# A change to a kernel

A Trainium2 kernel in raw Bass. Each change is traced through the code before it is run; then its result is given, and at the end why.

## The inputs

From the reference program:

~~~python
kernel_name = 'mk_cond_resid_d4_seqx_r8_8e6844'
~~~

The reference program's inputs, by name, type and shape:

~~~text
x: float32 [8, 128, 512]
itok_B_6_15: int32 [8]
itok_B_0_23: int32 [8]
condB_codebook: float32 [8]
itok_Bx16_0_63: int32 [8, 16]
itok_B_207_1644: int32 [8]
L0_cond_base_weight: float32 [512, 512]
L0_cond_base_bias: float32 [512]
L0_cond_lora_A_w: float32 [32, 16, 512]
L0_cond_lora_B_w: float32 [32, 512, 16]
L1_cond_W: float32 [512, 512]
L1_cond_b: float32 [512]
L1_cond_lora_As: float32 [32, 512, 16]
L1_cond_lora_Bs: float32 [32, 16, 512]
L2_cond_weight: float32 [512, 512]
L2_cond_scale_log: float32 [512, 4, 1]
L2_cond_lora_A: float32 [64, 512]
L2_cond_lora_B: float32 [512, 64]
L3_cond_Wq: float32 [4096, 512]
L3_cond_Wk: float32 [1024, 512]
L3_cond_Wv: float32 [1024, 512]
L3_cond_Wo: float32 [512, 4096]
L3_cond_q_norm_w: float32 [128]
L3_cond_k_norm_w: float32 [128]
L3_cond_k_cache: float32 [64, 32, 8, 128]
L3_cond_v_cache: float32 [64, 32, 8, 128]
~~~

## The kernel

This version passes the check below. Parts that the changes do not touch are left out, as marked.

~~~python
import math
from contextlib import ExitStack
import numpy as np
import concourse.bass as bass
from concourse import mybir
F32 = mybir.dt.float32
F32R = mybir.dt.float32r
I32 = mybir.dt.int32
ACT = mybir.ActivationFunctionType
ALU = mybir.AluOpType
AX = mybir.AxisListType
P = 128
B, T, DM = 8, 128, 512
C = DM // P
TOK = B * T
HALF = TOK // 2
# ... lines 17 to 20 left out
HQ, HK, D = 32, 8, 128
# ... lines 22 to 25 left out
KEYS = L + T
# ... lines 27 to 34 left out
NEG = -1e30
HD = D // 2
TWO_PI = 2.0 * math.pi
PI_1 = 6.28125
PI_2 = float(np.float32(round((TWO_PI - PI_1) * 2**21) / 2**21))
PI_3 = float(np.float32(TWO_PI - PI_1 - PI_2))
MAGIC = 1.5 * 2.0**23
PI_LOW = 3.1415925
def program(nc, x_t, ids0, ids1, codebook, table, lens, w0_t, b0, a0, bm0, w1_t, b1, a1, bm1,
            w2, scale_log, lora_a, lora_b_t, w_units, qw, kw, pages, inv_freq, out):
    with ExitStack() as ctx:
        def sb(name, shape, dt=F32):
            return ctx.enter_context(nc.sbuf_tensor(name, shape, dt))
        def sem(name):
            return ctx.enter_context(nc.semaphore(name))
        x_parts = nc.dram_tensor("x_parts", [B, P, 2, C, T], F32, kind="Internal").ap()
        rope_tabs = nc.dram_tensor("rope_tabs", [B, P, 4, D], F32, kind="Internal").ap()
        mask_rows = nc.dram_tensor("mask_rows", [B, L], F32, kind="Internal").ap()
        kv_batch = nc.dram_tensor("kv_batch", [B, NPP, D, 2, PROW], F32, kind="Internal").ap()
        ident = sb("ident", [P, P])
        w_first = sb("w_first", [P, WCOLS])
        acc = sb("acc", [P, B, DM])
        x_unit = sb("x_unit", [P, 2, C, T], F32R)
        tabs_u = sb("tabs_u", [P, 4, D])
        mask_u = sb("mask_u", [P, KEYS])
        k_raw = sb("k_raw", [P, L])
# ... lines 61 to 67 stand in the diff
                      scale_log, lora_a, lora_b_t, w_units, qw, kw, pages, table, inv_freq)
        attention(nc, x_parts, rope_tabs, mask_rows, kv_batch, ident, w_first, acc, unit_bufs, loaded, sent, w_units, out)
def linear_layers(nc, x_parts, rope_tabs, mask_rows, kv_batch, ident, w_first, acc, unit_bufs, loaded, sent, x_t, ids0, ids1,
                  codebook, lens, w0_t, b0, a0, bm0, w1_t, b1, a1, bm1, w2, scale_log,
                  lora_a, lora_b_t, w_units, qw, kw, pages, table, inv_freq):
    with ExitStack() as ctx:
        def sb(name, shape, dt=F32):
            return ctx.enter_context(nc.sbuf_tensor(name, shape, dt))
        def sem(name):
# ... lines 77 to 83 stand in the diff
        ids = sb("ids", [1, 2 * B], I32)
        x_unit, tabs_u, mask_u, k_raw, v_raw = unit_bufs
        a_raw = acc[:, 0:2, :]
        bm_raw = acc[:, 2:4, :]
        w2n = acc[:, 4:4 + C, :]
        ah, al = sb("ah", [P, 2, C, P], F32R), sb("al", [P, 2, C, P], F32R)
        bh, bl = sb("bh", [P, 2, DM], F32R), sb("bl", [P, 2, DM], F32R)
        own = sb("own", [P, B, T])
        hid = sb("hid", [P, 2, HALF])
        hidh, hidl = sb("hidh", [P, 2, HALF], F32R), sb("hidl", [P, 2, HALF], F32R)
        bias = sb("bias", [P, 2, C])
        la, lbt = sb("la", [R2, DM]), sb("lbt", [R2, DM])
        slog, scale, rscale = (sb(n, [P, C * GROUPS]) for n in ("slog", "scale", "rscale"))
        euler = sb("euler", [P, C * GROUPS])
        cb_raw, cb = sb("cb_raw", [P, NCODE]), sb("cb", [P, NCODE])
        cb_max, cb_inv, thr = sb("cb_max", [P, 1]), sb("cb_inv", [P, 1]), sb("thr", [P, NCODE])
        delta = sb("delta", [P, C, DM])
        chosen = sb("chosen", [P, 6, DM])
        qa, qb_, qc, qd, qe, qf = (chosen[:, n, :] for n in range(6))
        lens_i, lens_f = sb("lens_i", [P, B], I32), sb("lens_f", [P, B])
        tok_i, tok_f = sb("tok_i", [P, 1], I32), sb("tok_f", [P, 1])
        key_i, key_f = sb("key_i", [B, L], I32), sb("key_f", [B, L])
        pos = sb("pos", [P, B])
        invf = sb("invf", [P, HD])
# ... lines 108 to 114 stand in the diff
        pm = [ctx.enter_context(nc.psum_tensor(f"pm{i}", [P, DM], F32)) for i in range(2)]
        ld_table = sem("ld_table")
        ld_ids, ld_w0, ld_w1, ld_w2n = sem("ld_ids"), sem("ld_w0"), sem("ld_w1"), sem("ld_w2n")
        ld_x = [sem("ld_x0"), sem("ld_x1")]
        ld_adapt = [sem("ld_adapt0"), sem("ld_adapt1")]
        ld_w2, ld_small, ld_head = sem("ld_w2"), sem("ld_small"), sem("ld_head")
        consts = sem("consts")
        pool_step = sem("pool_step")
        hi_done, lo_done = sem("hi_done"), sem("lo_done")
        hid_hi, hid_lo = sem("hid_hi"), sem("hid_lo")
        misc_done = sem("misc_done")
        misc_free = [sem("misc_free0"), sem("misc_free1")]
        chunk_done = sem("chunk_done")
        resid = sem("resid")
        xh_new, xl_new = sem("xh_new"), sem("xl_new")
        dve_step = sem("dve_step")
# ... lines 131 to 149 stand in the diff
        block = ctx.enter_context(nc.Block())
        def gather(eng, first, last, name):
            rows = kv_batch.rearrange("b g d s n -> (b g) (d s n)")
            with eng.Fori(first, last) as n:
                page = eng.value_load(page_ids[0:1, bass.ds(n, 1)], min_val=0, max_val=PAGES - 1)
                eng.dma_start(rows[n], pages[page]).then_inc(sent[name], 16)
        def adapter_loads(eng, layer, first, last):
            a, bm = ((a0, bm0), (a1, bm1))[layer]
            for b in range(first, last):
                s = eng.value_load(ids[0:1, layer * B + b:layer * B + b + 1], min_val=0, max_val=31)
                rows = slice(b * R, (b + 1) * R)
                eng.dma_start(a_raw[rows, layer, :], a[s]).then_inc(ld_adapt[layer], 16)
                eng.dma_start(bm_raw[rows, layer, :], bm[s]).then_inc(ld_adapt[layer], 16)
        @block.sync
        def _(sp):
            sp.dma_start(ids[:, 0:B], ids0).then_inc(ld_ids, 16)
            sp.dma_start(ids[:, B:2 * B], ids1).then_inc(ld_ids, 16)
            sp.dma_start(page_ids[:, :], table).then_inc(ld_table, 16)
# ... lines 168 to 178 stand in the diff
            adapter_loads(sp, 1, 0, B)
            sp.wait_ge(lo_done, LO["W0"])
            sp.dma_start(w_raw[:, :, :], w1_t.rearrange("(c p) o -> p c o", p=P)).then_inc(ld_w1, 16)
            sp.wait_ge(ld_table, 16)
            gather(sp, 0, GATHER_SP, "pages_sp")
            for j in range(B):
                sp.dma_start(w_first[:, j * WCHUNK:(j + 1) * WCHUNK], w_units[j]).then_inc(ld_head, 16)
            sp.wait_ge(mask_done, 1)
# ... lines 187 to 212 stand in the diff
        def _(pool):
            pool.memset(ident[:, :], 0.0).then_inc(pool_step, 1)
            pool.memset(own[:, :, :], 1.0).then_inc(pool_step, 1)
            pool.memset(euler[:, :], math.e).then_inc(pool_step, 1)
            pool.wait_ge(pool_step, 3)
            pool.affine_select(out=ident[:, :], in_=ident[:, :], compare_op=ALU.not_equal, fill=1.0,
                               base=0, pattern=[[-1, P]], channel_multiplier=1).then_inc(consts, 1)
            pool.affine_select(out=own[:, :, :], in_=own[:, :, :], compare_op=ALU.is_ge, fill=0.0,
                               base=0, pattern=[[-R, B], [0, T]], channel_multiplier=1).then_inc(pool_step, 1)
            pool.wait_ge(pool_step, 4)
            pool.affine_select(out=own[:, :, :], in_=own[:, :, :], compare_op=ALU.is_ge, fill=0.0,
                               base=R - 1, pattern=[[R, B], [0, T]], channel_multiplier=-1).then_inc(consts, 1)
            pool.dma_start(slog[:, :], scale_log).then_inc(ld_small, 16)
            pool.dma_start(cb_raw[:, :], codebook.partition_broadcast(P)).then_inc(ld_small, 16)
            pool.dma_start(lens_i[:, :], lens.partition_broadcast(P)).then_inc(ld_small, 16)
            pool.dma_start(len_row_i[:, :], lens.rearrange("o b -> b o")).then_inc(ld_small, 16)
            pool.dma_start(invf[:, :], inv_freq.partition_broadcast(P)).then_inc(ld_small, 16)
            pool.dma_start(bias[:, 0, :], b0).then_inc(ld_small, 16)
            pool.dma_start(bias[:, 1, :], b1).then_inc(ld_small, 16)
            pool.dma_start(nw[:, 0, :, :].rearrange("p h d -> p (h d)"), qw.partition_broadcast(P)).then_inc(ld_small, 16)
            pool.dma_start(nw[:, 1, :, :].rearrange("p h d -> p (h d)"), kw.partition_broadcast(P)).then_inc(ld_small, 16)
            pool.iota(tok_i[:, :], pattern=[[0, 1]], base=0, channel_multiplier=1).then_inc(consts, 1)
            pool.iota(key_i[:, :], pattern=[[1, L]], base=0, channel_multiplier=0).then_inc(consts, 1)
            pool.wait_ge(ld_small, 16 * SMALL)
            pool.tensor_tensor(scale[:, :], euler[:, :], slog[:, :], ALU.pow).then_inc(consts, 1)
            def by_group(t):
                return t.rearrange("p (g i) -> p g i", g=GROUPS)
            for k in range(C):
                m = JOB[f"D{k}"]
                if k == 0:
                    pool.wait_ge(ld_w2n, 16)
                    pool.wait_ge(codes_done, 1)
                pool.wait_ge(misc_free[m % 2], m // 2 + 1)
                pool.tensor_tensor(w2n[:, k, :], w2n[:, k, :], delta[:, k, :], ALU.add).then_inc(pool_step, 1)
                pool.wait_ge(pool_step, 5 + k)
                per_group = rscale[:, k * GROUPS:(k + 1) * GROUPS].unsqueeze(2).broadcast_to([P, GROUPS, DM // GROUPS])
                pool.tensor_tensor(by_group(w2n[:, k, :]), by_group(w2n[:, k, :]), per_group, ALU.mult)\
                    .then_inc(normed, 1)
            pool.wait_ge(ld_table, 16)
            gather(pool, GATHER_SP, B * NPP, "pages_pool")
        @block.scalar
        def _(act):
            def copy(dst, src, **kw):
                return act.activation(dst, src, ACT.Copy, **kw)
            def adapters_high(layer):
                m = JOB[f"TA{layer}"]
                act.wait_ge(misc_done, m + 1)
# ... lines 260 to 276 stand in the diff
                m = JOB[f"H{g}"]
                act.wait_ge(misc_free[m % 2], m // 2 + 1)
                if g >= 2:
                    act.wait_ge(chunk_done, 4 * (g - 1))
                copy(hidh[:, g % 2, :], hid[:, g % 2, :]).then_inc(hid_hi, 1)
            def split_hi(g):
                act.wait_ge(chunk_done, 4 * (g + 1))
                for c in range(C):
                    act.wait_ge(resid, 4 * g + c + 1)
                    copy(xh[:, c, half(g)], xt[:, c, half(g)]).then_inc(xh_new, 1)
            def split_hi_2():
                for g, o in sorted(ORDER2):
                    act.wait_ge(chunk_done, place(g, C - 1) + 1)
                    act.wait_ge(resid, place(g, o) + 1)
                    copy(xh[:, o, half(g)], xt[:, o, half(g)]).then_inc(xh_new, 1)
            def weff_high(k):
                m = JOB[f"WT{k}"]
# ... lines 294 to 310 stand in the diff
            weff_high(3)
            act.wait_ge(trig_in, 1)
            act.activation(sinv[:, :, :], ang[:, :, :], ACT.Sin).then_inc(trig_out, 1)
            act.wait_ge(trig_in, 2)
            act.activation(cosv[:, :, :], turn[:, :, :], ACT.Sin).then_inc(trig_out, 1)
            split_hi_2()
            for b in range(B):
                m = JOB[f"ROWS{b}"]
                act.wait_ge(misc_done, m + 1)
                copy(acc[:, b, :], pm[m % 2][:, :]).then_inc(rows_done, 1)
        @block.tensor
        def _(pe):
            pe.wait_ge(consts, 1)
            def misc(name):
                m = JOB[name]
                if m >= 2:
                    pe.wait_ge(misc_free[m % 2], m // 2)
                return pm[m % 2]
            def adapters(layer):
                bank = misc(f"TA{layer}")
                for c in range(C):
                    mm = pe.transpose(bank[:, c * P:(c + 1) * P], a_raw[:, layer, c * P:(c + 1) * P], ident[:, :])
                mm.then_inc(misc_done, 1)
            def lora_delta(k):
                bank = misc(f"D{k}")
                pe.matmul(bank[:, :], lbt[:, k * P:(k + 1) * P], la[:, :], start=True, stop=True)\
                    .then_inc(misc_done, 1)
# ... lines 338 to 341 left out
            def hidden(g):
                layer = g // 2
                bank = misc(f"H{g}")
                for c in range(C):
                    mm = three(bank[:, :], ah[:, layer, c, :], al[:, layer, c, :],
                               xh[:, c, half(g)], xl[:, c, half(g)], c == 0, c == C - 1)
                mm.then_inc(misc_done, 1)
            def group(g, chunk=None):
                layer, slot = g // 2, (g // 2) % 2
                def base(o):
                    n = place(g, o)
                    if n >= 6:
                        pe.wait_ge(resid, n - 5)
                    cols = slice(o * P, (o + 1) * P)
                    for c in range(C):
                        mm = three(po[n % 6][:, :], wh[:, slot, c, cols], wl[:, slot, c, cols],
                                   xh[:, c, half(g)], xl[:, c, half(g)], c == 0, layer == 2 and c == C - 1)
                    return mm
                def adapter(o):
                    if o == 0:
                        pe.wait_ge(hid_hi, g + 1)
                        pe.wait_ge(hid_lo, g + 1)
                    cols = slice(o * P, (o + 1) * P)
                    return three(po[(4 * g + o) % 6][:, :], bh[:, layer, cols], bl[:, layer, cols],
                                 hidh[:, g % 2, :], hidl[:, g % 2, :], False, True)
                if chunk is not None:
                    base(chunk).then_inc(chunk_done, 1)
                    return
                for o in range(C):
                    base(o)
                    if o >= 1:
                        adapter(o - 1).then_inc(chunk_done, 1)
                adapter(C - 1).then_inc(chunk_done, 1)
            def weff_ready(k):
                m = JOB[f"WT{k}"]
                pe.wait_ge(weff_hi, k + 1)
                pe.wait_ge(misc_free[m % 2], m // 2 + 1)
            def weff(k):
                pe.wait_ge(weff_done, k + 1)
                bank = misc(f"WT{k}")
                for c in range(C):
                    mm = pe.transpose(bank[:, c * P:(c + 1) * P], delta[:, k, c * P:(c + 1) * P], ident[:, :])
                mm.then_inc(misc_done, 1)
            def adapters_ready(layer):
                m = JOB[f"TA{layer}"]
                pe.wait_ge(hi_done, HI[f"BM{layer}"])
# ... lines 388 to 399 stand in the diff
            group(0)
            pe.wait_ge(ld_adapt[1], 16 * 2 * B)
            adapters(1)
            group(1)
            def parts_ready(g):
                pe.wait_ge(xh_new, C * (g - 1))
                pe.wait_ge(xl_new, C * (g - 1))
# ... lines 407 to 418 stand in the diff
                    if o >= 2:
                        weff(o)
                    weff_ready(o)
                elif o == 0:
                    parts_ready(5)
                group(g, o)
            pe.wait_ge(misc_free[0], 7)
            pe.wait_ge(misc_free[1], 7)
            for b in range(B):
                pe.wait_ge(resid, place(4 + b // 4, C - 1) + 1)
                if b >= 2:
                    pe.wait_ge(rows_done, b - 1)
                bank = pm[JOB[f"ROWS{b}"] % 2]
                for c in range(C):
                    mm = pe.transpose(bank[:, c * P:(c + 1) * P], xt[:, c, b * T:(b + 1) * T], ident[:, :])
                mm.then_inc(misc_done, 1)
        @block.vector
        def _(dve):
            steps = [0]
            def link(ins):
                steps[0] += 1
                ins.then_inc(dve_step, 1)
                dve.wait_ge(dve_step, steps[0])
            def low(dst, src, hi):
                return dve.tensor_tensor(dst, src, hi, ALU.subtract)
            def adapters_low(layer):
                m = JOB[f"TA{layer}"]
                dve.wait_ge(hi_done, HI[f"TA{layer}"])
                low(al[:, layer, :, :].rearrange("p c r -> p (c r)"), pm[m % 2][:, :],
                    ah[:, layer, :, :].rearrange("p c r -> p (c r)")).then_inc(misc_free[m % 2], 1)
                dve.wait_ge(hi_done, HI[f"BM{layer}"])
                low(bl[:, layer, :], bm_raw[:, layer, :], bh[:, layer, :]).then_inc(lo_done, 1)
            def hidden_mask(g):
                m = JOB[f"H{g}"]
                dve.wait_ge(misc_done, m + 1)
                if g == 0:
                    dve.wait_ge(consts, 2)
                dve.scalar_tensor_tensor(
                    out=hid[:, g % 2, :], in0=pm[m % 2][:, :], scalar=float(1 + g // 2),
                    in1=own[:, 4 * (g % 2):4 * (g % 2) + 4, :].rearrange("p b t -> p (b t)"),
                    op0=ALU.mult, op1=ALU.mult).then_inc(misc_free[m % 2], 1)
            def hidden_low(g):
                dve.wait_ge(hid_hi, g + 1)
                low(hidl[:, g % 2, :], hid[:, g % 2, :], hidh[:, g % 2, :]).then_inc(hid_lo, 1)
            def residual_2():
                for n, (g, o) in enumerate(ORDER2):
                    dve.wait_ge(chunk_done, 17 + n)
                    dve.tensor_tensor(xt[:, o, half(g)], po[(16 + n) % 6][:, :], xt[:, o, half(g)], ALU.add)\
# ... lines 467 to 475 stand in the diff
                    n = 4 * g + o
                    dve.wait_ge(chunk_done, n + 1)
                    dve.scalar_tensor_tensor(out=xt[:, o, half(g)], in0=po[n % 6][:, :],
                                             scalar=bias[:, layer, o:o + 1], in1=xt[:, o, half(g)],
                                             op0=ALU.add, op1=ALU.add).then_inc(resid, 1)
                for o in range(C):
                    dve.wait_ge(xh_new, 4 * g + o + 1)
                    low(xl[:, o, half(g)], xt[:, o, half(g)], xh[:, o, half(g)]).then_inc(xl_new, 1)
            def mark(ins):
                steps[0] += 1
                ins.then_inc(dve_step, 1)
                return steps[0]
            def leg(dst, k, t, keep, code):
                return mark(dve.tensor_scalar(dst, w2n[:, k, :], thr[:, t:t + 1], cb[:, code:code + 1],
                                              keep, ALU.mult))
            def mask_by(dst, k, t, keep, after):
                dve.wait_ge(dve_step, after)
                return mark(dve.scalar_tensor_tensor(out=dst, in0=w2n[:, k, :], scalar=thr[:, t:t + 1],
                                                     in1=dst, op0=keep, op1=ALU.mult))
            def join(dst, other, after):
                dve.wait_ge(dve_step, after)
                return mark(dve.tensor_tensor(dst, dst, other, ALU.add))
            def codes_left(k):
                if k == 0:
                    dve.wait_ge(codes_done, 1)
                else:
# ... lines 502 to 514 left out
            def codes_right(k, left, n3):
                scale_k = scale[:, k * GROUPS:(k + 1) * GROUPS].unsqueeze(2).broadcast_to([P, GROUPS, DM // GROUPS])
                leg(qb_, k, 6, ALU.is_le, 6)
                n2 = leg(qd, k, 6, ALU.is_gt, 7)
                n3 = join(qe, qf, n3)
                n2 = join(qb_, qd, n2)
                n3 = mask_by(qe, k, 5, ALU.is_le, n3)
                n2 = mask_by(qb_, k, 5, ALU.is_gt, n2)
                left = mask_by(qa, k, 3, ALU.is_le, left)
                n2 = join(qe, qb_, n2)
                n2 = mask_by(qe, k, 3, ALU.is_gt, n2)
                dve.wait_ge(dve_step, n2)
                link(dve.tensor_tensor(qa, qa, qe, ALU.add))
                link(dve.tensor_tensor(qa, qa, w2n[:, k, :], ALU.subtract))
                link(dve.tensor_tensor(qa, qa, w2n[:, k, :], ALU.add))
                link(dve.tensor_tensor(qa.rearrange("p (g i) -> p g i", g=GROUPS),
                                       qa.rearrange("p (g i) -> p g i", g=GROUPS), scale_k, ALU.mult))
                dve.tensor_tensor(delta[:, k, :], delta[:, k, :], qa, ALU.add).then_inc(weff_done, 1)
            def weff_low(k):
                m = JOB[f"WT{k}"]
                dve.wait_ge(weff_hi, k + 1)
                low(wl[:, 0, :, k * P:(k + 1) * P], pm[m % 2][:, :].rearrange("p (c o) -> p c o", c=C),
                    wh[:, 0, :, k * P:(k + 1) * P]).then_inc(misc_free[m % 2], 1)
# ... lines 538 to 543 left out
                link(dve.tensor_tensor(thr[:, 0:NCODE - 1], cb[:, 0:NCODE - 1], cb[:, 1:NCODE], ALU.add))
                link(dve.tensor_scalar(thr[:, 0:NCODE - 1], thr[:, 0:NCODE - 1], 0.5, None, ALU.mult))
                dve.wait_ge(consts, 5)
                dve.reciprocal(rscale[:, :], scale[:, :]).then_inc(codes_done, 1)
            def angles():
                mark(dve.tensor_copy(lens_f[:, :], lens_i[:, :]))
                mark(dve.tensor_copy(key_f[:, :], key_i[:, :]))
                mark(dve.tensor_copy(len_row[:, :], len_row_i[:, :]))
                link(dve.tensor_copy(tok_f[:, :], tok_i[:, :]))
                dve.tensor_scalar(maskb[:, :], key_f[:, :], len_row[:, 0:1], NEG,
                                  ALU.is_ge, ALU.mult).then_inc(mask_done, 1)
                link(dve.tensor_scalar(pos[:, :], lens_f[:, :], tok_f[:, 0:1], None, ALU.add))
                link(dve.tensor_tensor(ang[:, :, :], invf[:, :].unsqueeze(1).broadcast_to([P, B, HD]),
                                       pos[:, :].unsqueeze(2).broadcast_to([P, B, HD]), ALU.mult))
                link(dve.tensor_scalar(turn[:, :, :], ang[:, :, :], 1.0 / TWO_PI, MAGIC, ALU.mult, ALU.add))
                link(dve.tensor_scalar(turn[:, :, :], turn[:, :, :], MAGIC, None, ALU.subtract))
                for part in (PI_1, PI_2, PI_3):
                    link(dve.scalar_tensor_tensor(out=ang[:, :, :], in0=turn[:, :, :], scalar=-part,
                                                  in1=ang[:, :, :], op0=ALU.mult, op1=ALU.add))
                link(dve.tensor_scalar(ang[:, :, :], ang[:, :, :], PI_LOW, -PI_LOW, ALU.min, ALU.max))
                dve.tensor_scalar(turn[:, :, :], ang[:, :, :], -1.0, None, ALU.mult).then_inc(trig_in, 1)
                dve.wait_ge(trig_in, 1)
                link(dve.tensor_tensor(turn[:, :, :], turn[:, :, :], ang[:, :, :], ALU.max))
                dve.tensor_scalar(turn[:, :, :], turn[:, :, :], -1.0, math.pi / 2, ALU.mult, ALU.add)\
                    .then_inc(trig_in, 1)
            def rope_tables():
                dve.tensor_scalar(nws[:, :, 0, :], nw[:, :, 1, :], -1.0, None, ALU.mult)
# ... lines 571 to 596 stand in the diff
            part = codes_left(0)
            residual(0)
            adapters_low(1)
            codes_right(0, *part)
# ... lines 601 to 616 stand in the diff
            weff_low(3)
            residual_2()
def load_x(sp, u, x_parts, x_unit):
    return sp.dma_start(x_unit[:, :, :, :].rearrange("p s c t -> p (s c t)").bitcast(F32),
                        x_parts[u % B].rearrange("p s c t -> p (s c t)"))
def load_tabs(sp, u, rope_tabs, tabs_u):
    return sp.dma_start(tabs_u[:, :, :], rope_tabs[u % B])
def load_mask(sp, u, mask_rows, mask_u):
    return sp.dma_start(mask_u[:, 0:L], mask_rows[bass.ds(u % B, 1), :].partition_broadcast(P))
def load_keys(sp, u, kv_batch, k_raw):
    keys = kv_batch[u % B, :, :, 0].rearrange("g d (h k) -> h d g k", h=HK)[u // B]
    return sp.dma_start(k_raw[:, :].rearrange("d (g k) -> d g k", g=NPP), keys)
def load_values(sp, u, kv_batch, v_raw):
    rows = kv_batch[u % B].rearrange("g (k q) s (a d) -> (g k) q s a d", q=HK // 2, a=2)
    head = rows[:, u // (2 * B), 1, (u // B) % 2]
    return sp.dma_start(v_raw[:, :, :], head.rearrange("(t p) d -> p t d", p=P))
def attention(nc, x_parts, rope_tabs, mask_rows, kv_batch, ident, w_first, acc, unit_bufs, loaded, sent, w_units, out):
    with ExitStack() as ctx:
        def sb(name, shape, dt=F32):
            return ctx.enter_context(nc.sbuf_tensor(name, shape, dt))
        def sem(name):
            return ctx.enter_context(nc.semaphore(name))
        w_split = sb("w_split", [P, 2, 2 * WCOLS], F32R)
        x_unit, tabs_u, mask_u, k_raw, v_raw = unit_bufs
        w_raw_u = sb("w_raw_u", [P, WCHUNK])
        kh, kl = sb("kh", [P, KEYS], F32R), sb("kl", [P, KEYS], F32R)
# ... lines 643 to 651 left out
        qh, ql = sb("qh", [P, REP * T], F32R), sb("ql", [P, REP * T], F32R)
# ... lines 653 to 655 left out
        ph, pl = sb("ph", [P, KT, REP * T], F32R), sb("pl", [P, KT, REP * T], F32R)
        oh, ol = sb("oh", [P, REP * T], F32R), sb("ol", [P, REP * T], F32R)
# ... lines 658 to 661 left out
        py = ctx.enter_context(nc.psum_tensor("py", [P, DM], F32))
# ... lines 663 to 668 left out
        S = {n: sem(n) for n in names} | loaded
# ... lines 670 to 678 left out
        def _(sp):
            def x_load(u):
                wait(sp, "kv_done", u)
                load_x(sp, u, x_parts, x_unit).then_inc(S["ld_x"], 16)
            def tabs_load(u):
                wait(sp, "q_parts", u)
                wait(sp, "k_roped", u)
                load_tabs(sp, u, rope_tabs, tabs_u).then_inc(S["ld_tabs"], 16)
# ... lines 687 to 789 left out
        def _(act):
            def copy(dst, src, **kw):
                return act.activation(dst, src, ACT.Copy, **kw)
# ... lines 793 to 803 left out
            def k_high(u):
                wait(act, "s_done", REP * u)
                act.wait_ge(S["ld_k"], 16 * (u + 1))
                copy(kh[:, 0:L], k_raw[:, :]).then_inc(S["k_hi"], 1)
            def v_high(u):
                wait(act, "o_done", u)
                act.wait_ge(S["ld_v"], 16 * (u + 1))
                copy(vh[:, 0:L // P, :], v_raw[:, :, :]).then_inc(S["v_hi"], 1)
                wait(act, "kv_done", u + 1)
                copy(vh[:, L // P, :], pkv[:, D:2 * D]).then_inc(S["vnew_hi"], 1)
            def w_high(n):
                wait(act, "kv_done", n)
                act.wait_ge(S["ld_w"], 16 * (n + 1))
                copy(w_split[:, 0, bass.ds(((n + B) % (2 * B)) * WCHUNK, WCHUNK)], w_raw_u[:, :])\
                    .then_inc(S["w_hi"], 1)
            def o_high(u):
                wait(act, "o_done", u + 1)
                wait(act, "wo_done", REP * u)
                copy(oh[:, :], py[:, :]).then_inc(S["o_hi"], 1)
            def softmax(u, h):
                n = REP * u + h + 1
                wait(act, "masked", n)
                copy(shift[:, h:h + 1], mx[:, h:h + 1], scale=q_neg[:, h:h + 1]).then_inc(S["shifted"], 1)
# ... lines 827 to 829 left out
            def p_high(u, n):
                wait(act, "p_turned", KT * u + n + 1)
                copy(ph[:, n, :], sc[:, n % 4, :]).then_inc(S["p_hi"], 1)
            def q_high(u):
                wait(act, "q_turned", u + 1)
                copy(qh[:, :], pq[:, :]).then_inc(S["q_hi"], 1)
            def new_k_high(u):
                wait(act, "k_turned", u + 1)
                copy(kh[:, L:KEYS], px[:, 0:T]).then_inc(S["kt_hi"], 1)
# ... lines 839 to 863 left out
            for lo, hi in W0_PARTS:
                copy(w_split[:, 0, lo:hi], w_first[:, lo:hi]).then_inc(S["w0_hi"], 1)
# ... lines 866 to 879 left out
        def _(pe):
# ... lines 881 to 884 left out
            def project(u, bank, lo, hi):
                off = head_off(u)
                for c in range(C):
# ... lines 888 to 890 left out
                    mm = three(bank, x_unit[:, 0, c, :], x_unit[:, 1, c, :], w_split[:, 0, cols],
                               w_split[:, 1, cols], c == 0, c == C - 1)
                return mm
            def project_q(u):
                pe.wait_ge(S["ld_x"], 16 * (u + 1))
# ... lines 896 to 900 left out
            def turn_q(u):
                pe.wait_ge(S["q_roped"], u + 1)
                for h in range(REP):
                    mm = pe.transpose(pq[:, h * T:(h + 1) * T], qr[:, h, :], ident[:, :])
                mm.then_inc(S["q_turned"], 1)
            def turn_k(u):
                pe.wait_ge(S["k_roped"], u + 1)
                wait(pe, "added", REP * (u - 1))
                pe.transpose(px[:, 0:T], kr[:, :], ident[:, :]).then_inc(S["k_turned"], 1)
            def score(u, h):
# ... lines 911 to 917 left out
                q = slice(h * T, (h + 1) * T)
# ... lines 919 to 923 left out
            def turn_probs(u, n):
# ... lines 925 to 928 left out
                for h in range(REP):
                    mm = pe.transpose(sc[:, n % 4, h * T:(h + 1) * T], probs[:, h, n * P:(n + 1) * P], ident[:, :])
# ... lines 931 to 940 left out
            def output(u, h):
# ... lines 942 to 947 left out
                q = slice(h * T, (h + 1) * T)
# ... lines 949 to 991 left out
        def _(dve):
            def low(dst, src, hi):
                return dve.tensor_tensor(dst, src, hi, ALU.subtract)
# ... lines 995 to 1014 left out
            def rope_k(u):
                dve.wait_ge(S["k_norm"], u + 1)
                for dst, s in ((k1[:, :], 0), (k2[:, 0:HD], 1), (k2[:, HD:D], 2)):
                    src, tab = ((pkv[:, 0:D], tabs_u[:, 2, :]), (pkv[:, HD:D], tabs_u[:, 3, 0:HD]),
                                (pkv[:, 0:HD], tabs_u[:, 3, HD:D]))[s]
                    last = dve.scalar_tensor_tensor(out=dst, in0=src, scalar=k_rstd[:, 0:1], in1=tab,
# ... lines 1021 to 1027 left out
            def o_low(u):
                dve.wait_ge(S["o_hi"], u + 1)
                low(ol[:, :], py[:, :], oh[:, :]).then_inc(S["o_lo"], 1)
            def v_new_low(u):
                dve.wait_ge(S["vnew_hi"], u + 1)
                low(vl[:, L // P, :], pkv[:, D:2 * D], vh[:, L // P, :]).then_inc(S["vnew_lo"], 1)
            def p_low(u, n):
                dve.wait_ge(S["p_hi"], KT * u + n + 1)
                low(pl[:, n, :], sc[:, n % 4, :], ph[:, n, :]).then_inc(S["p_lo"], 1)
            def q_low(u):
                dve.wait_ge(S["q_hi"], u + 1)
                low(ql[:, :], pq[:, :], qh[:, :]).then_inc(S["q_lo"], 1)
            def new_k_low(u):
                dve.wait_ge(S["kt_hi"], u + 1)
                low(kl[:, L:KEYS], px[:, 0:T], kh[:, L:KEYS]).then_inc(S["kt_lo"], 1)
            def add(u, h):
# ... lines 1044 to 1047 left out
                part = acc[:, bass.ds(u % B, 1), :].rearrange("p o n -> p (o n)")
                dve.scalar_tensor_tensor(out=part, in0=out_bank[h % 2][:, :], scalar=inv_total[:, h:h + 1],
                                         in1=part, op0=ALU.mult, op1=ALU.add).then_inc(S["added"], 1)
# ... lines 1051 to 1080 left out
            for n, (lo, hi) in enumerate(W0_PARTS):
                dve.wait_ge(S["w0_hi"], n + 1)
                low(w_split[:, 1, lo:hi], w_first[:, lo:hi], w_split[:, 0, lo:hi]).then_inc(S["w0_lo"], 1)
# ... lines 1084 to 1095 left out
def kernel(x, itok_B_6_15, itok_B_0_23, condB_codebook, itok_Bx16_0_63, itok_B_207_1644,
# ... lines 1097 to 1105 left out
    def by_chunk(bias):
        return np.ascontiguousarray(np.asarray(bias).reshape(C, P).T)
# ... lines 1108 to 1115 left out
    arrays = {
        "x_t": turned(x, 2, 0, 1).reshape(DM, TOK),
# ... lines 1118 to 1122 left out
        "w0_t": turned(L0_cond_base_weight, 1, 0),
# ... lines 1124 to 1145 left out
    out = nc.dram_tensor("out_x", (B, T, DM), F32, kind="ExternalOutput").ap()
# ... lines 1147 to 1149 left out
~~~

## The check

Each version is built for the chip and then run in the instruction-level simulator with its race detector on. The run must end, and the outputs must be finite and agree with the reference within bounds. A version can fail by a data race, a semaphore race, a deadlock, NaN or inf, wrong values, a read of memory that it has not written, or a refusal by the build. The simulator fills memory that was never written with NaN and refuses most reads of bytes that still belong to an earlier tile.

## Change 1, to the kernel above

~~~diff
--- before.py
+++ after.py
@@ -61,7 +61,7 @@
         v_raw = sb("v_raw", [P, L // P, D])
         unit_bufs = (x_unit, tabs_u, mask_u, k_raw, v_raw)
         loaded = {n: sem(n) for n in ("ld_x", "ld_tabs", "ld_mask", "ld_k", "ld_v")}
-        sent = {n: sem(f"sent_{n}") for n in ("x_half0", "x_half1", "tabs0", "tabs1", "mask",
+        sent = {n: sem(f"sent_{n}") for n in ("x_half0", "x_half1", "mask",
                                               "pages_sp", "pages_pool")}
         linear_layers(nc, x_parts, rope_tabs, mask_rows, kv_batch, ident, w_first, acc, unit_bufs, loaded, sent, x_t, ids0,
                       ids1, codebook, lens, w0_t, b0, a0, bm0, w1_t, b1, a1, bm1, w2,
@@ -77,7 +77,8 @@
             return ctx.enter_context(nc.semaphore(name))
         page_ids = sb("page_ids", [1, B * NPP], I32)
         xt = sb("xt", [P, C, TOK])
-        xh, xl = sb("xh", [P, C, TOK], F32R), sb("xl", [P, C, TOK], F32R)
+        parts = sb("parts", [P, 2, C, TOK], F32R)
+        xh, xl = parts[:, 0, :, :], parts[:, 1, :, :]
         w_raw = sb("w_raw", [P, C, DM])
         wh = sb("wh", [P, 2, C, DM], F32R)
         wl = sb("wl", [P, 2, C, DM], F32R)
@@ -108,7 +109,8 @@
         ang, turn, cosv, sinv = (w_raw[:, c, :].rearrange("p (b d) -> p b d", b=B) for c in range(4))
         nw = sb("nw", [P, 2, 2, HD])
         nws = sb("nws", [P, 2, 2, HD])
-        tabs = chosen[:, 0:2, :].rearrange("p s (k d) -> p s k d", k=4)
+        TS = 4
+        tabs = chosen[:, 0:TS, :].rearrange("p s (k d) -> p s k d", k=4)
         len_row_i, len_row = sb("len_row_i", [B, 1], I32), sb("len_row", [B, 1])
         maskb = sb("maskb", [B, L])
         po = [ctx.enter_context(nc.psum_tensor(f"po{i}", [P, DM], F32)) for i in range(6)]
@@ -131,19 +133,19 @@
         weff_done, weff_hi = sem("weff_done"), sem("weff_hi")
         trig_in, trig_out = sem("trig_in"), sem("trig_out")
         codes_done, normed = sem("codes_done"), sem("normed")
-        tabs_done, tabs_sent = sem("tabs_done"), [sent["tabs0"], sent["tabs1"]]
+        tabs_done, tabs_sent = sem("tabs_done"), [sem(f"tabs_sent{t}") for t in range(TS)]
         mask_done = sem("mask_done")
         rows_done = sem("rows_done")
         GR = 6
-        JOB = {n: m for m, n in enumerate(["D0", "D1", "D2", "D3", "TA0", "H0", "H1", "TA1", "H2", "WT0",
-                                           "H3", "WT1", "WT2", "WT3"]
+        JOB = {n: m for m, n in enumerate(["D0", "D1", "TA0", "H0", "D2", "D3", "H1", "TA1", "H2", "H3",
+                                           "WT0", "WT1", "WT2", "WT3"]
                                           + [f"ROWS{b}" for b in range(B)])}
         ORDER2 = [(4, 0), (4, 1), (5, 0), (5, 1), (4, 2), (5, 2), (4, 3), (5, 3)]
         LAYER2_PARTS = [4 * 5, 4 * 6]
         def place(g, o):
             return 4 * g + o if g < 4 else 16 + ORDER2.index((g, o))
-        HI = {n: m + 1 for m, n in enumerate(["W0", "X0", "TA0", "BM0", "X1", "W1", "TA1", "BM1"])}
-        LO = {n: m + 1 for m, n in enumerate(["W0", "X0", "BM0", "X1", "W1", "BM1"])}
+        HI = {n: m + 1 for m, n in enumerate(["X0", "TA0", "BM0", "W0", "X1", "W1", "TA1", "BM1"])}
+        LO = {n: m + 1 for m, n in enumerate(["X0", "BM0", "W0", "X1", "W1", "BM1"])}
         SMALL = 9
         def half(g):
             return slice((g % 2) * HALF, (g % 2 + 1) * HALF)
@@ -168,11 +170,10 @@
             sp.dma_start(la[:, :], lora_a).then_inc(ld_w2, 16)
             sp.dma_start(lbt[:, :], lora_b_t).then_inc(ld_w2, 16)
             for t in range(2):
-                if t == 0:
-                    sp.dma_start(w_raw[:, :, :], w0_t.rearrange("(c p) o -> p c o", p=P)).then_inc(ld_w0, 16)
                 sp.dma_start(xt[:, :, t * HALF:(t + 1) * HALF],
                              x_t[:, t * HALF:(t + 1) * HALF].rearrange("(c p) t -> p c t", p=P)).then_inc(ld_x[t], 16)
                 if t == 0:
+                    sp.dma_start(w_raw[:, :, :], w0_t.rearrange("(c p) o -> p c o", p=P)).then_inc(ld_w0, 16)
                     sp.wait_ge(ld_ids, 32)
                     adapter_loads(sp, 0, B // 2, B)
             sp.dma_start(w2n, w2.rearrange("(k p) i -> p k i", p=P)).then_inc(ld_w2n, 16)
@@ -187,26 +188,26 @@
             sp.dma_start(mask_rows, maskb[:, :]).then_inc(sent["mask"], 16)
             for b in range(B):
                 sp.wait_ge(tabs_done, b + 1)
-                sp.dma_start(rope_tabs[b], tabs[:, b % 2, :, :]).then_inc(tabs_sent[b % 2], 16)
+                sp.dma_start(rope_tabs[b], tabs[:, b % TS, :, :]).then_inc(tabs_sent[b % TS], 16)
             for h in range(2):
                 for b in range(h * B // 2, (h + 1) * B // 2):
                     sp.wait_ge(xh_new, LAYER2_PARTS[h])
                     sp.wait_ge(xl_new, LAYER2_PARTS[h])
-                    for s, part in enumerate((xh, xl)):
-                        sp.dma_start(x_parts[b, :, s], part[:, :, b * T:(b + 1) * T].bitcast(F32))\
+                    for s in range(2):
+                        sp.dma_start(x_parts[b, :, s], parts[:, s, :, b * T:(b + 1) * T].bitcast(F32))\
                             .then_inc(sent[f"x_half{h}"], 16)
                 if h == 0:
                     sp.wait_ge(sent["mask"], 16)
                     load_mask(sp, 0, mask_rows, mask_u).then_inc(loaded["ld_mask"], 16)
                     for t in tabs_sent:
-                        sp.wait_ge(t, 16 * B // 2)
+                        sp.wait_ge(t, 16 * B // TS)
                     load_tabs(sp, 0, rope_tabs, tabs_u).then_inc(loaded["ld_tabs"], 16)
                     sp.wait_ge(sent["pages_sp"], 16 * GATHER_SP)
                     sp.wait_ge(sent["pages_pool"], 16 * (B * NPP - GATHER_SP))
                     load_keys(sp, 0, kv_batch, k_raw).then_inc(loaded["ld_k"], 16)
                     load_values(sp, 0, kv_batch, v_raw).then_inc(loaded["ld_v"], 16)
-            sp.wait_ge(sent["x_half0"], 16 * B)
-            load_x(sp, 0, x_parts, x_unit).then_inc(loaded["ld_x"], 16)
+                    sp.wait_ge(sent["x_half0"], 16 * B)
+                    load_x(sp, 0, x_parts, x_unit).then_inc(loaded["ld_x"], 16)
             sp.wait_ge(ld_head, 16 * B)
             sp.wait_ge(sent["x_half1"], 16 * B)
         @block.gpsimd
@@ -260,17 +261,21 @@
                 copy(ah[:, layer, :, :].rearrange("p c r -> p (c r)"), pm[m % 2][:, :]).then_inc(hi_done, 1)
                 act.wait_ge(ld_adapt[layer], 16 * 2 * B)
                 copy(bh[:, layer, :], bm_raw[:, layer, :]).then_inc(hi_done, 1)
-            act.wait_ge(ld_ids, 32)
-            adapter_loads(act, 0, 0, B // 2)
-            act.wait_ge(ld_w0, 16)
-            copy(wh[:, 0, :, :], w_raw[:, :, :]).then_inc(hi_done, 1)
-            act.wait_ge(ld_x[0], 16)
-            copy(xh[:, :, half(0)], xt[:, :, half(0)]).then_inc(hi_done, 1)
-            for k in range(C):
+            def lora_half(k):
                 m = JOB[f"D{k}"]
                 act.wait_ge(misc_done, m + 1)
                 copy(delta[:, k, :], pm[m % 2][:, :], scale=0.5).then_inc(misc_free[m % 2], 1)
+            act.wait_ge(ld_ids, 32)
+            adapter_loads(act, 0, 0, B // 2)
+            lora_half(0)
+            lora_half(1)
+            act.wait_ge(ld_x[0], 16)
+            copy(xh[:, :, half(0)], xt[:, :, half(0)]).then_inc(hi_done, 1)
             adapters_high(0)
+            act.wait_ge(ld_w0, 16)
+            copy(wh[:, 0, :, :], w_raw[:, :, :]).then_inc(hi_done, 1)
+            lora_half(2)
+            lora_half(3)
             act.wait_ge(ld_x[1], 16)
             copy(xh[:, :, half(1)], xt[:, :, half(1)]).then_inc(hi_done, 1)
             def hidden_hi(g):
@@ -294,17 +299,17 @@
                 act.wait_ge(misc_done, m + 1)
                 copy(wh[:, 0, :, k * P:(k + 1) * P],
                      pm[m % 2][:, :].rearrange("p (c o) -> p c o", c=C)).then_inc(weff_hi, 1)
+            hidden_hi(0)
             act.wait_ge(ld_w1, 16)
             copy(wh[:, 1, :, :], w_raw[:, :, :]).then_inc(hi_done, 1)
-            hidden_hi(0)
             hidden_hi(1)
             split_hi(0)
             adapters_high(1)
             hidden_hi(2)
             split_hi(1)
-            weff_high(0)
             split_hi(2)
             hidden_hi(3)
+            weff_high(0)
             split_hi(3)
             weff_high(1)
             weff_high(2)
@@ -388,12 +393,14 @@
                 pe.wait_ge(lo_done, LO[f"BM{layer}"])
                 pe.wait_ge(misc_free[m % 2], m // 2 + 1)
             pe.wait_ge(ld_w2, 32)
-            for k in range(C):
-                lora_delta(k)
+            lora_delta(0)
+            lora_delta(1)
             pe.wait_ge(ld_adapt[0], 16 * 2 * B)
             adapters(0)
             adapters_ready(0)
             hidden(0)
+            lora_delta(2)
+            lora_delta(3)
             pe.wait_ge(hi_done, HI["X1"])
             pe.wait_ge(lo_done, LO["X1"])
             hidden(1)
@@ -407,12 +414,12 @@
             parts_ready(2)
             adapters_ready(1)
             hidden(2)
-            weff(0)
             group(2)
             parts_ready(3)
             hidden(3)
+            weff(0)
+            group(3)
             weff(1)
-            group(3)
             parts_ready(4)
             for g, o in ORDER2:
                 if g == 4:
@@ -467,9 +474,10 @@
                         .then_inc(resid, 1)
                     if n == 1:
                         rope_tables()
-                for m, (g, o) in enumerate(sorted(ORDER2)):
-                    dve.wait_ge(xh_new, 17 + m)
-                    low(xl[:, o, half(g)], xt[:, o, half(g)], xh[:, o, half(g)]).then_inc(xl_new, 1)
+                    if o == C - 1:
+                        for c in range(C):
+                            dve.wait_ge(xh_new, 4 * g + c + 1)
+                            low(xl[:, c, half(g)], xt[:, c, half(g)], xh[:, c, half(g)]).then_inc(xl_new, 1)
             def residual(g):
                 layer = g // 2
                 for o in range(C):
@@ -571,26 +579,26 @@
                 link(dve.tensor_copy(nws[:, :, 1, :], nw[:, :, 0, :]))
                 dve.wait_ge(trig_out, 2)
                 for b in range(B):
-                    if b >= 2:
-                        dve.wait_ge(tabs_sent[b % 2], 16 * (b // 2))
+                    if b >= TS:
+                        dve.wait_ge(tabs_sent[b % TS], 16 * (b // TS))
                     for trig, w, k in ((cosv, nw, 0), (sinv, nws, 1)):
                         last = dve.tensor_tensor(
-                            tabs[:, b % 2, k::2, :].rearrange("p s (h d) -> p s h d", h=2),
+                            tabs[:, b % TS, k::2, :].rearrange("p s (h d) -> p s h d", h=2),
                             trig[:, b, :].unsqueeze(1).unsqueeze(1).broadcast_to([P, 2, 2, HD]),
                             w[:, :, :, :], ALU.mult)
                     last.then_inc(tabs_done, 1)
-            dve.wait_ge(hi_done, HI["W0"])
-            low(wl[:, 0, :, :], w_raw[:, :, :], wh[:, 0, :, :]).then_inc(lo_done, 1)
             dve.wait_ge(hi_done, HI["X0"])
             low(xl[:, :, half(0)], xt[:, :, half(0)], xh[:, :, half(0)]).then_inc(lo_done, 1)
             adapters_low(0)
+            dve.wait_ge(hi_done, HI["W0"])
+            low(wl[:, 0, :, :], w_raw[:, :, :], wh[:, 0, :, :]).then_inc(lo_done, 1)
             dve.wait_ge(hi_done, HI["X1"])
             low(xl[:, :, half(1)], xt[:, :, half(1)], xh[:, :, half(1)]).then_inc(lo_done, 1)
+            hidden_mask(0)
+            hidden_low(0)
             codes()
             dve.wait_ge(hi_done, HI["W1"])
             low(wl[:, 1, :, :], w_raw[:, :, :], wh[:, 1, :, :]).then_inc(lo_done, 1)
-            hidden_mask(0)
-            hidden_low(0)
             hidden_mask(1)
             hidden_low(1)
             angles()
@@ -601,16 +609,16 @@
             hidden_mask(2)
             hidden_low(2)
             residual(1)
-            weff_low(0)
             part = codes_left(1)
             residual(2)
             hidden_mask(3)
             hidden_low(3)
             codes_right(1, *part)
+            weff_low(0)
             part = codes_left(2)
             residual(3)
+            codes_right(2, *part)
             weff_low(1)
-            codes_right(2, *part)
             part = codes_left(3)
             weff_low(2)
             codes_right(3, *part)
~~~

### Trace

1. The diff, in order.
 - `sent` drops `tabs0`, `tabs1`.
 - `xh`, `xl` become views of one tensor `parts` [P, 2, C, TOK], F32R.
 - `tabs` grows from 2 to TS = 4 slots of `chosen`.
 - `tabs_sent` becomes four local semaphores.
 - `JOB`, `HI`, `LO` are renumbered: `JOB` decides which bank `pm[m % 2]` a job uses and which `misc_free` semaphore frees it.
 - SP: the `w_raw` load goes behind the first `xt` load; the table stores use `b % TS`; `x_parts` stores read `parts`; `load_x` moves into the `h == 0` branch.
 - ACT: `lora_half(k)` replaces the loop, split 0, 1 before `X0` and 2, 3 after `W0`; `hidden_hi(0)` goes before the `W1` copy; `weff_high(0)` moves later.
 - PE: `lora_delta(2)`, `(3)` go behind `hidden(0)`; `weff(0)`, `weff(1)` move later.
 - DVE: `residual_2` makes low parts inside its loop; tables rotate over TS; the `W0` low part goes after `adapters_low(0)`; `hidden_mask(0)` goes before `codes()`; `weff_low` calls move.

2. Names. The only printed users of `tabs0` and `tabs1` were in the `tabs_sent` line, now four `sem(...)` calls. `parts` holds 2·C·TOK = 2·4·1024 fp32 elements, the sum of the old pair, so there is no space growth. The slice `parts[:, 0, :, :]` is [P, C, TOK], the old shape, and its writers still use the names `xh` and `xl`.

3. Table slots. `chosen` is [P, 6, DM]; slots 0 to 3 are `qa` to `qd`. `tabs` is [P, 4, 4, 128], 512 elements a slot. B = 8: b = 0 to 3 write freely, b = 4 waits for `tabs_sent[0] >= 16`, b = 7 for `tabs_sent[3] >= 16`. SP finally waits for 16·8//4 = 32 on each, two stores each. Could a table write hit live `qc` or `qd`? `rope_tables()` runs at n == 1 of `residual_2`, behind `codes_right(3, ...)` on DVE. Its last op reads only `qa` of these, and the links and `n2` waits before it cover the joins. The counts agree.

4. Job numbers. D0 0, D1 1, TA0 2, H0 3, D2 4, D3 5, H1 6, TA1 7, H2 8, H3 9, WT0 10 to WT3 13. PE issues D0, D1, `adapters(0)`, `hidden(0)`, D2, D3, `hidden(1)`, then TA1, H2, H3, WT0, WT1, and so on, so `misc_done` reaches m + 1 in job order. Bank 0 takes D0, TA0, D2, H1, H2, WT0, WT2; bank 1 takes D1, H0, D3, TA1, H3, WT1, WT3. Seven frees each agree with `pe.wait_ge(misc_free[0], 7)`.

5. Numbers of the split steps. `HI`: X0 1, TA0 2, BM0 3, W0 4, X1 5, W1 6, TA1 7, BM1 8. `LO`: X0 1, BM0 2, W0 3, X1 4, W1 5, BM1 6. ACT's copies come as X0, TA0, BM0, W0, X1, W1, and DVE's lows as X0, BM0, W0, X1, W1, so the values match their producers. SP's reuse of `w_raw` waits for `lo_done >= 3`, which is the W0 low; that closes the overwrite.

6. Is every bank of the early jobs freed by something that can run? The first trips:
 - D0 and D1 have m < 2, so PE waits for no free. ACT `lora_half(0)` waits `misc_done >= 1` and raises `misc_free[0]` to 1; `lora_half(1)` raises `misc_free[1]` to 1.
 - ACT copies X0: `hi_done` = 1. DVE makes its low: `lo_done` = 1.
 - PE TA0, m = 2, waits `misc_free[0] >= 1`, met; `misc_done` = 3.
 - ACT `adapters_high(0)`: `hi_done` 2, then 3. DVE `adapters_low(0)`: `misc_free[0]` = 2, `lo_done` = 2.
 - PE `adapters_ready(0)` waits `hi_done >= 3`, `lo_done >= 2`, `misc_free[0] >= 2`: all met. `hidden(0)`, m = 3, waits `misc_free[1] >= 1`, met; `misc_done` = 4.
 - PE D2, m = 4, waits `misc_free[0] >= 2`, met; `misc_done` = 5.
 - ACT copies W0: `hi_done` = 4. DVE makes the W0 low: `lo_done` = 3. ACT `lora_half(2)` waits `misc_done >= 5`, met: `misc_free[0]` = 3.

7. D3. PE `lora_delta(3)` calls `misc("D3")`, m = 5, and runs `pe.wait_ge(misc_free[m % 2], m // 2)`, that is `misc_free[1] >= 2`. The value is 1, from D1. Which line gives the second increment? The next job of bank 1 is H0, m = 3, and its free is in `hidden_mask(0)` on DVE: `.then_inc(misc_free[m % 2], 1)`.

8. When does DVE reach `hidden_mask(0)`? After the W0 low the stream is `dve.wait_ge(hi_done, HI["X1"])`, the X1 low, then `hidden_mask(0)`. The wait is for `hi_done >= 5`; the value is 4. The fifth increment is ACT's `copy(xh[:, :, half(1)], ...).then_inc(hi_done, 1)`.

9. When does ACT reach that copy? Its stream after `lora_half(2)` is `lora_half(3)`, then `act.wait_ge(ld_x[1], 16)`, then the copy. `lora_half(3)` begins with `act.wait_ge(misc_done, m + 1)`, that is `misc_done >= 6`. The value is 5, and the sixth increment is on PE's D3 matmul.

10. The circle: PE at D3 needs `misc_free[1] >= 2` from DVE's `hidden_mask(0)`; DVE needs `hi_done >= 5` from ACT's X1 copy; ACT needs `misc_done >= 6` from PE's D3. Can another increment break it? `misc_free[1]` is raised only by consumers of odd jobs: D1 has done so, H0 is behind DVE's wait, D3's own consumer is ACT's blocked `lora_half(3)`, and TA1 and later are behind PE. `hi_done` is raised only by ACT copies, `misc_done` only by PE. Pool and SP raise none of the three. Each engine has its own instruction stream, as the Trainium skill's architecture overview says, and a stream blocked at a wait does not pass it to reach the later line. The old order had no such ring: D2 and D3 were jobs 2 and 3, freed by `lora_half` alone.

11. Remaining places, briefly. `residual_2` waits `xh_new >= 4*g + c + 1`: g = 4 gives 17 to 20, g = 5 gives 21 to 24. ACT's `split_hi_2` goes through sorted (g, o) and raises it in that order; the g = 4 block follows (4, 3) at n = 6, whose residual is issued before the wait. `load_x` waits for `x_half0` at 16·8 = 128, matching 4 batches of 2 stores. `weff_low(0)` on DVE follows `codes_right(1)`, and WT1 on PE waits for `weff_done >= 2`, which that call raises. These close, but all lie behind the stop.

12. Weighing. The accesses before the stop are ordered by the waits in step 6, and step 10's ring depends on no timing: with every load landed, PE, ACT and DVE stop with `misc_free[1]` = 1, `hi_done` = 4, `misc_done` = 5. The forecast is a hang on every schedule, ahead of anything in later code.

Verdict before the run: it deadlocks (chance of passing: 2 in 100).

### Result

The version deadlocked.

~~~text
DeadlockException: Deadlock detected!
simulate(): machine quiescent with 15 timeline(s) still parked — deadlock:
  Core 0: ACT waits for PE, PE waits for ACT.
  The program has branches, so an instruction said to be still to come may never run.
  Core 0: ACT is stuck at I-498 (Activation, kernel.py:257): misc_done (Sem128) is 5 and must be >= 6. PE I-636 (Matmult, kernel.py:341) would add 1, but PE is stuck at it; 16 more instructions would add to it.
  Core 0: PE is stuck at I-636 (Matmult, kernel.py:341): misc_free1 (Sem130) is 1 and must be >= 2. ACT I-498 (Activation, kernel.py:257) would add 1, but ACT is stuck at it; 5 more instructions would add to it.
  Core 0: DVE is stuck at I-1148 (TensorTensor, 
~~~

## Trying a fix

Step 10 found this ring. ACT's `misc_done` 5 of 6 is `lora_half(3)`; PE's `misc_free1` 1 of 2 is D3. DVE's cut line is likely its X1 wait, before `hidden_mask(0)`. H0's free must come before that wait.

~~~diff
--- before.py
+++ after.py
@@ -593,7 +593,7 @@
             dve.wait_ge(hi_done, HI["W0"])
             low(wl[:, 0, :, :], w_raw[:, :, :], wh[:, 0, :, :]).then_inc(lo_done, 1)
+            hidden_mask(0)
             dve.wait_ge(hi_done, HI["X1"])
             low(xl[:, :, half(1)], xt[:, :, half(1)], xh[:, :, half(1)]).then_inc(lo_done, 1)
-            hidden_mask(0)
             hidden_low(0)
             codes()
~~~

`hidden_mask(0)` needs only `misc_done >= 4` and `consts >= 2`, both raised ahead of D3. It lifts `misc_free[1]` to 2, so D3, `lora_half(3)` and X1 follow. `hidden_low(0)` stays behind the X1 low, as its `hid_hi` comes after ACT's X1 copy. Counts and space do not change. The printed later waits close in order; the risk is a race or a wait in left-out lines, such as `codes_left`, that the hang hid. Chance of passing: 88 in 100.

The patched version passed the check.

The run confirms that the ring is gone: H0's free now comes before DVE's X1 wait, which cures the fault and keeps the new job order. The X1 low part gains no new wait on PE: ACT's X1 copy already stood behind `lora_half(3)`, and so behind D3, which PE issues after `hidden(0)`. PE itself waits for `consts` only at 1; Pool raises it to 2, and needs nothing of the ring for it. The patched version was not run on a chip.

## Why change 1 failed

The rule is in the code: `misc(name)` makes PE wait for `misc_free[m % 2]` to reach `m // 2`, so a job needs the frees of all earlier jobs of its bank. Before the change D3 was job 3, ahead of H0, and needed only D1's free.

A chip would hang as well (not run): the Trainium skill's page "Debugging Trainium Hangs" lists unsatisfiable semaphore waits as a cause.

The trace in hindsight. The trace's forecast of a hang was right. Steps 7 to 10 decided it: D3's demand, H0 as its only reachable source, then DVE behind X1 and ACT behind D3. Its stop values for `misc_free[1]` and `misc_done` are those in the message.

Step 10 has one slip. It says of the old order that D2 and D3 were "freed by `lora_half` alone". That function exists only in the change; the old code used a plain `for k in range(C)` loop on ACT, and D3's wait there was met by D1's copy in that loop. The finding is unaffected.

The patched version, which differs only in where `hidden_mask(0)` stands, settles the table slots, `residual_2` and the later jobs for the simulator.

To carry over. When jobs that share rotating PSUM banks are renumbered, find for each job the earlier job whose free it now waits for, and check that the engine giving that free is not itself held behind a step that follows the waiting job.
